# Graph network: adjacency build, GCN, GraphSAGE, GRU steps, decoder

A Trainium2 kernel in raw Bass, and a series of changes to it. Each change is traced through the code, then its result is given.

The kernel builds two dense adjacency tables in DRAM from 100000 edges: `W_adj` holds fp32 weights and `C_adj` holds fp16 edge counts. It runs the stages of `stage_list()` over 49 node chunks, grouped into 13 units of four chunks. PE multiplies, ACT and DVE move PSUM results into `unit_out`, `h_nm`, `h_fm` and `h_parts`, and GpSimd keeps some unit outputs in `x_nm`. A stage with `feeds` ends in an adjacency product over four sweeps: wide stages use fp32 features, and narrow stages use two fp16 parts that are scaled up first and scaled down on leaving PSUM for `sum_fm`. The SBUF buffers lie in one arena, and explicit semaphore counts, with offsets carried from stage to stage in `Bases`, order the engines.

## The inputs

The reference program's inputs, by name, type and shape:

~~~text
x: float32 [6250, 128]
src: int32 [100000]
dst: int32 [100000]
edge_attr_8: float32 [100000, 8]
edge_weight: float32 [100000]
L0_gnn_W1: float32 [128, 128]
L0_gnn_b1: float32 [128]
L0_gnn_W2: float32 [128, 128]
L0_gnn_b2: float32 [128]
L0_gnn_W3: float32 [128, 128]
L0_gnn_b3: float32 [128]
L0_gnn_Wl: float32 [128, 128]
L0_gnn_bl: float32 [128]
L1_gnn_W1_self: float32 [128, 128]
L1_gnn_W1_neigh: float32 [128, 128]
L1_gnn_b1: float32 [128]
L1_gnn_W2_self: float32 [128, 128]
L1_gnn_W2_neigh: float32 [128, 128]
L1_gnn_b2: float32 [128]
L2_gnn_enc_w1: float32 [128, 128]
L2_gnn_enc_b1: float32 [128]
L2_gnn_enc_w2: float32 [128, 128]
L2_gnn_enc_b2: float32 [128]
L2_gnn_conv_w: float32 [5, 128, 128]
L2_gnn_gru_wih: float32 [384, 128]
L2_gnn_gru_whh: float32 [384, 128]
L2_gnn_gru_bih: float32 [384]
L2_gnn_gru_bhh: float32 [384]
L2_gnn_dec_w1: float32 [128, 128]
L2_gnn_dec_b1: float32 [128]
L2_gnn_dec_w2: float32 [128, 128]
L2_gnn_dec_b2: float32 [128]
L3_gnn_W: float32 [128, 128]
L3_gnn_b: float32 [128]
~~~

## The kernel

This version passes the check below. Parts that the changes do not touch are left out, as marked.

~~~python
from contextlib import ExitStack, contextmanager
import concourse.bass as bass
from concourse import mybir
F32, BF16, F16 = mybir.dt.float32, mybir.dt.bfloat16, mybir.dt.float16
I32, U16 = mybir.dt.int32, mybir.dt.uint16
ALU, ACT, AX = mybir.AluOpType, mybir.ActivationFunctionType, mybir.AxisListType.X
ds = bass.ds
P = 128
D = 128
N = 6250
E = 100000
CHUNKS = -(-N // P)
NP = CHUNKS * P
TAIL = N - (CHUNKS - 1) * P
STEPS = 5
EPS = 1e-5
ARENA = 49000
EP = 125
TILES = E // EP
TB = 8
B = EP * TB
NB = E // B
DUMP = NP * NP
SPARE = 1024
KEY_BIT = 0x20000000
BANK = 512
UC = 4
UNITS = -(-CHUNKS // UC)
PAD = UNITS * UC
BLOCKS = UNITS
SWEEPS = ((0, 4, 0), (4, 3, 4), (7, 3, 0), (10, 3, 4))
SLOT = 4 * BANK
LAP = 8
LAPS = (CHUNKS - 1) // LAP
USED0 = LAP
LN_SCALE = 1024.0
WEIGHTS = ("W1", "W2", "W3T", "Wl", "W1s", "W1n", "W2s", "W2n", "E1T", "E2T", "D1T", "D2T", "L3W",
           "wihT0", "wihT1", "wihT2", "whhT0", "whhT1", "whhT2", "cT0", "cT1", "cT2", "cT3", "cT4")
ROWS = ("b1", "b2", "bl", "sb1", "sb2", "db2", "b4")
COLS = ("b3", "eb1", "eb2", "bi0", "bi1", "bi2", "bh0", "bh1", "bh2", "db1")
def block_width(b):
    return min(BANK, NP - b * BANK)
def walk(eng, lead, main, after):
    lead(0, 0)
    main(0, 0)
    with eng.Fori(0, (UNITS - 1) // 2) as i:
        for q in (1, 0):
            j = 2 * i + (2 - q)
            lead(j, q)
            after(2 * i + (1 - q), 1 - q)
            main(j, q)
    after(UNITS - 1, 0)
def nothing(j, q):
    pass
class Count:
    def __init__(self, eng, sem):
        self.eng, self.sem, self.n, self.over = eng, sem, 0, None
    def mark(self, ins):
        ins.then_inc(self.sem, 1)
        self.n += 1
    def value(self, back=0):
        n = self.n - back
        return n if self.over is None else self.over[0] * self.over[1] + n
    def wait(self, back=0):
        self.eng.wait_ge(self.sem, self.value(back))
    @contextmanager
    def loop(self, start, end, per):
        base = self.n
        with self.eng.Fori(start, end) as i:
            self.over, self.n = (i, per), base - start * per
            yield i
            assert self.n == base - start * per + per, (self.n, base, per)
        self.over, self.n = None, base + (end - start) * per
def carve(arena):
    at = [0]
    def take(parts, shape, dtype):
        size = 1
        for s in shape:
            size *= s
        words = -(-size * (2 if dtype in (BF16, F16, U16) else 4) // 32) * 8
        ap = arena[0:parts, at[0]:at[0] + words]
        at[0] += words
        assert at[0] <= arena.shape[1], at[0]
        if dtype != F32:
            ap = ap.bitcast(dtype)
        ap = ap[:, 0:size]
        if len(shape) > 1:
            names = "abcd"[:len(shape)]
            ap = ap.rearrange(f"p ({' '.join(names)}) -> p {' '.join(names)}",
                              **{n: s for n, s in zip(names, shape)})
        return ap
    return take, at
def build_adjacency(nc, io, sems, persist, take, psum):
# ... lines 94 to 103 left out
    V = take(EP, [TILES, 5], BF16)
# ... lines 105 to 122 left out
    with block:
# ... lines 124 to 156 left out
            def row(b, slot):
                act.dma_start(krow[:, slot, :].bitcast(I32),
                              rows[ds(b, 1), :].to_broadcast([EP, B])).then_inc(row_in[slot], 16)
# ... lines 160 to 168 left out
        def _(pool):
            for to, step in ((ramp, 0), (pcol, 1)):
                pool.iota(to, [[1, to.shape[1]]], base=0, channel_multiplier=step,
                          allow_small_or_imprecise_dtypes=True).then_inc(s["ramps"], 1)
            pool.iota(spare0, [[1, TB]], base=0, channel_multiplier=TB).then_inc(s["ramps"], 1)
            pool.memset(nudge, 0.0).then_inc(s["ramps"], 1)
            pool.wait_ge(s["ramps"], 4)
            for u in range(2):
                pool.wait_ge(w_zeroed[u], 16 * (CHUNKS // 2 + 1))
            add_batches(pool, W_adj, idx, wsum, F32, cell_slot, w_slot, nudge,
                        s["cell_set"], s["slot_filled"], s["w_added"])
        @block.vector
        def _(dve):
            step = Count(dve, s["dve_step"])
            def link(ins):
                step.mark(ins)
                step.wait()
# ... lines 186 to 211 left out
            def compare(b, slot, arrivals):
# ... lines 213 to 228 left out
                dve.wait_ge(s["hot_set"], b + 1)
                dve.tensor_tensor(ohv[:, slot], ohh[:, slot].unsqueeze(2).to_broadcast([EP, TB, 4, CHUNKS]),
                                  V[:, ds(b * TB, TB), 0:4].unsqueeze(3).to_broadcast([EP, TB, 4, CHUNKS]),
                                  ALU.mult).then_inc(s["equal_set"], 1)
            def merge(b, slot):
                dve.wait_ge(s["batch_counted"], b + 1)
                sums = psS[0:EP, slot, 0:TB * 5].rearrange("p (i c) -> p i c", c=5)
                at = ds(b * TB, TB)
                dve.tensor_reduce(wsum[:, at], sums[:, :, 0:3], AX, ALU.add)
                dve.tensor_copy(cnt[:, at], sums[:, :, 3])
                if not isinstance(b, int) or b >= 1:
                    dve.wait_ge(s["cell_set"], b)
                dve.tensor_scalar(mask, sums[:, :, 4], 0.0, -1.0, ALU.is_equal, ALU.mult).then_inc(s["merged"], 1)
                dve.wait_ge(s["merged"], 2 * b + 1)
                dve.tensor_tensor(mask, mask, flip[:, at], ALU.bitwise_and).then_inc(s["merged"], 1)
                dve.wait_ge(s["merged"], 2 * b + 2)
                dve.tensor_tensor(idx[:, at], mask, spare[:, at], ALU.bitwise_xor).then_inc(s["cell_set"], 1)
            compare(0, 0, 1)
            for b in range(3):
# ... lines 248 to 286 left out
def add_batches(pool, table, idx, values, dtype, cell_slot, value_slot, nudge, cell_set, slot_filled, added):
    idx16 = idx.bitcast(U16)
    slots16 = cell_slot.rearrange("p a b -> p (a b)").bitcast(U16)
    def batch(b, slot, first=False):
# ... lines 291 to 296 left out
        if not first:
            pool.wait_ge(added, 16 * TB * b)
        pool.tensor_tensor(nudge, nudge, nudge, ALU.add).then_inc(slot_filled, 1)
        pool.wait_ge(slot_filled, 3 * b + 3) if first else None
        for j in range(TB):
            pool.indirect_dma_start(table, bass.IndirectOffsetOnAxis(cell_slot[:, slot, j:j + 1], 0),
                                    value_slot[:, slot, j:j + 1], None, compute_op=ALU.add).then_inc(added, 16)
    batch(0, 0, True)
    batch(1, 1)
# ... lines 306 to 309 left out
def stage_list():
    stages = [("start", None, (True, None, True)), ("gcn", 0, (True, None, True)), ("gcn", 1, (True, None, True)),
              ("gcn", 2, (False, "ln", False)),
              ("sage", 0, None), ("split", 0, (False, 0, False)),
              ("sage", 1, None), ("encode", None, None), ("split", 1, (False, 1, False))]
    stages += [("gru", n, (False, 1, False)) for n in range(STEPS - 1)]
    return stages + [("gru", STEPS - 1, None), ("decode", None, (False, "ln", True)), ("last", None, None)]
class Bases:
    def __init__(self):
        self.products = self.read = self.seconds = 1
        self.features = self.inputs = self.gates = self.norms = 0
        self.used, self.sweep, self.selfs, self.sum_dve, self.sum_act = USED0, 0, 0, 0, 0
    def advance(self, name, arg, feeds):
        has = lambda *names: UNITS if name in names else 0
        self.products += has("gcn", "sage", "gru", "decode", "last", "encode")
        self.seconds += has("sage", "split", "decode", "encode") + (UNITS if (name, arg) in
                                                           [("gcn", 2)] + [("gru", n) for n in range(STEPS - 1)] else 0)
        self.features += UNITS if feeds else 0
        self.inputs += has("gcn", "sage", "last", "split")
        self.gates += has("gru")
        self.norms += UNITS if (name, arg) in (("gcn", 2), ("sage", 1)) or name in ("decode", "last") else 0
        self.read += has("gcn", "sage", "gru", "last")
def run_layers(nc, io, sems, persist, take, at, psum):
# ... lines 333 to 354 left out
    work = take(P, [UC, D], F32)
    weights = take(P, [len(WEIGHTS), D], F32)
    wt = {n: weights[:, i, :] for i, n in enumerate(WEIGHTS)}
    wih = weights[:, WEIGHTS.index("wihT0"):WEIGHTS.index("wihT0") + 3, :].rearrange("p w f -> p (w f)")
    rows = take(P, [len(ROWS), D], F32)
    row = {n: rows[:, i, :] for i, n in enumerate(ROWS)}
    cols = take(P, [len(COLS)], F32)
    col = {n: cols[:, i:i + 1] for i, n in enumerate(COLS)}
    br, bz = take(P, [1], F32), take(P, [1], F32)
    W3l, gates = take(P, [D], F32), take(P, [3 * D], F32)
    b3wide = unit_out[:, 0, 0, :]
    row3l = take(P, [D], F32)
    ident, ident16 = take(P, [P], F32), take(P, [P], F16)
    dinv_w, dinv_c, rdeg, dmask = (take(P, [PAD], F32) for _ in range(4))
    stats, meanvar = take(P, [UC, 6], F32), take(P, [UC, 2], F32)
    std, rstd = take(P, [UC], F32), take(P, [UC], F32)
    eps = take(P, [1], F32)
    extremes, peak, top_abs = take(P, [2], F32), take(P, [2], F32), take(P, [1], F32)
    expo, expo2 = take(P, [1], I32), take(P, [1], I32)
    up, down = take(P, [2], F32), take(P, [2], F32)
# ... lines 375 to 384 left out
    def unit(ap, j):
        return ap[:, ds(j * BANK, BANK)]
    def nodes(ap, j):
        return ap[:, ds(j * UC, UC), :]
    def bank_nm(b):
        return psum[:, b, :].rearrange("p (c f) -> p c f", f=D)
    block = nc.Block()
    with block:
        @block.gpsimd
        def _(pool):
            pool.memset(ident, 1.0).then_inc(s["ident_set"], 1)
            pool.memset(nudge, 0.0).then_inc(s["kept"], 1)
            pool.wait_ge(s["ident_set"], 1)
            pool.affine_select(out=ident, in_=ident, compare_op=ALU.is_equal, fill=0.0, base=0,
# ... lines 399 to 401 left out
            for k, (name, arg, feeds) in enumerate(stages):
                if (name, arg) in (("gcn", 2), ("sage", 1)) or name == "decode":
                    before = units_before(stages, k)
                    bias = {"gcn": row["sb2"], "sage": None, "decode": row["b4"]}[name]
                    def keep(j, q):
                        pool.wait_ge(s["unit_set"], j + (before + 1))
                        if bias is None:
                            ins = pool.tensor_copy(nodes(x_nm, j), unit_out[:, q])
                        else:
                            ins = pool.tensor_tensor(nodes(x_nm, j), unit_out[:, q],
                                                     bias.unsqueeze(1).to_broadcast([P, UC, D]), ALU.add)
                        ins.then_inc(s["kept"], 1)
                    walk(pool, nothing, keep, nothing)
                if name == "split":
# ... lines 416 to 420 left out
        def _(sp):
# ... lines 422 to 427 left out
            sp.dma_start(rows, io["rows"].rearrange("r f -> (r f)").unsqueeze(0).to_broadcast([P, len(ROWS) * D])
                         .rearrange("p (r f) -> p r f", f=D)).then_inc(s["loaded"], 16)
            sp.dma_start(cols, io["cols"]).then_inc(s["loaded"], 16)
            used, wide_before = USED0, True
            for _, _, feeds in stages:
# ... lines 433 to 444 left out
                    def load(c, slot):
                        sp.dma_start(ring[:, slot, 0:width], table[ds(c * P, P), c0:c0 + width]) \
                            .then_inc(landed[slot], 16)
# ... lines 448 to 457 left out
            with sp.Fori(0, UNITS - 1) as j:
                sp.wait_ge(s["unit_set"], j + (norms + 1))
                sp.dma_start(out[ds(j * BANK, BANK), :].rearrange("(c p) f -> p c f", p=P),
                             nodes(h_nm, j)).then_inc(s["out_written"], 16)
            sp.wait_ge(s["unit_set"], norms + UNITS)
            sp.dma_start(out[(CHUNKS - 1) * P:, :], h_nm[0:TAIL, CHUNKS - 1, :]).then_inc(s["out_written"], 16)
            sp.wait_ge(s["out_written"], 16 * UNITS)
        @block.tensor
        def _(pe):
# ... lines 467 to 469 left out
            pe.matmul(psum[:, 4, 0:D], wt["W3T"], wt["Wl"], start=True, stop=True).then_inc(s["products"], 1)
            pe.matmul(psum[:, 6, 0:D], wt["W3T"], wt["Wl"], start=True, stop=True).then_inc(s["seconds"], 1)
            pe.matmul(psum[:, 5, 0:D], b3wide, wt["Wl"], start=True, stop=True).then_inc(s["chunk_used"], USED0)
            for k, (name, arg, feeds) in enumerate(stages):
                if k:
# ... lines 475 to 477 left out
                def wait_read(j, behind):
                    if isinstance(j, int) and j < behind:
                        return
                    if name in ("encode", "decode"):
                        pe.wait_ge(s["new_set"], j + (base_new + 1 - behind))
                    else:
                        pe.wait_ge(s["products_read"], j + (base.read + 1 - behind))
# ... lines 485 to 518 left out
                def seconds(j, q):
                    def wait_second(behind):
                        if isinstance(j, int) and j < behind:
                            return
                        pe.wait_ge(s["seconds_read"], j + (base.seconds + 1 - behind))
# ... lines 524 to 536 left out
                    elif name == "encode":
                        wait_second(2)
                        pe.wait_ge(s["new_set"], j + (base_new + 1))
                        pe.matmul(psum[:, 6 + q, :], wt["E2T"], unit(sum_fm, j), start=True, stop=True) \
                            .then_inc(s["seconds"], 1)
                    elif name == "decode":
                        wait_second(2)
                        pe.wait_ge(s["new_set"], j + (base_new + 1))
                        for c in range(UC):
                            ins = pe.matmul(psum[:, 6 + q, c * D:(c + 1) * D], own_in[:, q, c * P:(c + 1) * P],
                                            wt["D2T"], start=True, stop=True)
                        ins.then_inc(s["seconds"], 1)
                    elif name == "gru" and feeds:
                        pe.wait_ge(s["unit_set"], j + (base_units + 1))
                        if not (isinstance(j, int) and j == UNITS - 1):
                            pe.wait_ge(s["gates_set"], 2 * j + (2 * base.gates + 3))
                        else:
                            wait_second(1)
                        for c in range(UC):
                            ins = pe.transpose(psum[:, 4, c * P:(c + 1) * P],
                                               unit_out[:, q].rearrange("p c f -> p (c f)")[:, c * P:(c + 1) * P], ident)
                        ins.then_inc(s["seconds"], 1)
                def chunk(c, slot, sweep, arrivals, begin=False, unit_of=None):
                    first, n, bank = SWEEPS[sweep]
# ... lines 561 to 574 left out
                def own_features(sweep):
                    first, n, bank = SWEEPS[sweep]
                    for c in range(first * UC, min((first + n) * UC, CHUNKS)):
                        to = psum[:, bank + c // UC - first, c % UC * P:c % UC * P + P]
                        for part in range(1 if wide else 2):
                            lhs = h_nm[:, c, :] if wide else h_parts[:, part, c * P:(c + 1) * P]
                            ins = pe.matmul(to, lhs, ident if wide else ident16, start=False, stop=False,
                                            skip_group_check=True)
                    ins.then_inc(s["selfs_added"], 1)
# ... lines 584 to 595 left out
                def run(i, half, c0):
                    for u in range(4):
                        c = c0 + u
                        need = (i * 2 + (half + (u == 3))) + (feat + 1)
                        chunk(c, 4 * half + u, 0, 16 * i + 16 * (laps + 1), False, need)
# ... lines 601 to 614 left out
                for sweep in range(len(SWEEPS)):
                    if sweep:
                        if sweep == 1:
                            pe.wait_ge(s["features_set"], feat + UNITS)
                            if (name, arg) == ("gcn", 2):
                                pe.wait_ge(s["seconds_read"], base.seconds + UNITS)
                        else:
                            pe.wait_ge(s["sum_dve"], base.sum_dve_before) if base.sum_dve_before else None
# ... lines 623 to 642 left out
        def _(act):
            base = Bases()
            act.wait_ge(s["loaded"], 80)
            act.activation(tick[:, 5:6], cols[:, 0:1], ACT.Copy).then_inc(s["seconds_read"], 1)
            act.activation(tick[:, 6:7], cols[:, 0:1], ACT.Copy).then_inc(s["new_set"], 1)
            act.activation(b3wide, col["b3"].to_broadcast([P, D]), ACT.Copy).then_inc(s["b3_spread"], 1)
            act.wait_ge(s["deg_set"], 2)
            act.activation(dinv_w, dinv_w, ACT.Sqrt).then_inc(s["deg_root"], 1)
            act.activation(dinv_c, dinv_c, ACT.Sqrt).then_inc(s["deg_root"], 1)
            for k, (name, arg, feeds) in enumerate(stages):
# ... lines 653 to 660 left out
                def lead(j, q):
                    if name in ("gcn", "sage", "last"):
                        if not isinstance(j, int):
                            act.wait_ge(s["products"], j + (base.products - 1))
                        if name == "sage":
                            act.activation(own_in[:, q], unit(h_fm, j), ACT.Copy)
                        act.activation(sum_in[:, q], unit(sum_fm, j), ACT.Copy).then_inc(s["inputs_set"], 1)
                    elif name == "split":
                        if not isinstance(j, int):
                            act.wait_ge(s["seconds"], j + (base.seconds - 1))
                        act.activation(sum_in[:, q], unit(h_fm, j), ACT.Copy).then_inc(s["inputs_set"], 1)
                    elif name == "gru":
                        act.wait_ge(s["probs_in"], 2 * j + (2 * base.gates + 1))
                        act.activation(gate_r, psum[:, 4, :], ACT.Sigmoid, bias=br).then_inc(s["gates_set"], 1)
                        act.wait_ge(s["probs_in"], 2 * j + (2 * base.gates + 2))
                        act.activation(gate_z, psum[:, 5, :], ACT.Sigmoid, bias=bz).then_inc(s["gates_set"], 1)
                def main(j, q):
                    if name == "encode":
                        act.wait_ge(s["products"], j + (base.products + 1))
                        act.activation(unit(sum_fm, j), psum[:, 4 + q, :], ACT.Relu, bias=col["eb1"]) \
                            .then_inc(s["new_set"], 1)
                    elif name == "decode":
                        act.wait_ge(s["products"], j + (base.products + 1))
                        if not isinstance(j, int):
                            act.wait_ge(s["seconds"], j + (base.seconds - 1))
                        act.activation(own_in[:, q], psum[:, 4 + q, :], ACT.Relu, bias=col["db1"]) \
                            .then_inc(s["new_set"], 1)
                    elif name == "gru":
                        act.wait_ge(s["products_read"], j + (base.read + 1))
                        act.activation(new_n, pre_n, ACT.Tanh, bias=col["bi2"]).then_inc(s["new_set"], 1)
                        act.wait_ge(s["unit_set"], j + (base_units + 1))
                        act.activation(unit(h_fm, j), unit_out[:, q].rearrange("p c f -> p (c f)"), ACT.Copy) \
                            .then_inc(s["kept"], 1)
                    if norm and name != "decode":
                        root(j)
                def root(j):
                    act.wait_ge(s["var_set"], j + (base.norms + 1))
                    act.activation(std, meanvar[:, :, 1], ACT.Sqrt, bias=eps).then_inc(s["std_set"], 1)
                def after(j, q):
                    if (name, arg) == ("gcn", 2) or name == "sage":
                        act.wait_ge(s["seconds"], j + (base.seconds + 1))
                        act.wait_ge(s["seconds_read"], j + base.seconds)
                        act.activation(tick[:, 7:8], cols[:, 0:1], ACT.Copy)
                        act.activation(unit(h_fm, j), psum[:, 6 + q if name == "gcn" else q, :], ACT.Copy) \
                            .then_inc(s["seconds_read"], 1)
                    elif name == "split" or (name == "gru" and feeds):
                        act.wait_ge(s["seconds"], j + (base.seconds + 1))
                        bank = 4 + q if name == "split" else 4
                        which = arg if name == "split" else 1
                        act.activation(unit(h_parts[:, 0, :], j), psum[:, bank, :], ACT.Copy,
                                       scale=up[:, which:which + 1]).then_inc(s["hi_set"], 1)
                    elif name == "encode":
                        act.wait_ge(s["seconds"], j + (base.seconds + 1))
                        act.activation(unit(h_fm, j), psum[:, 6 + q, :], ACT.Identity, bias=col["eb2"]) \
                            .then_inc(s["seconds_read"], 1)
                    elif name == "decode":
                        act.wait_ge(s["seconds_read"], j + (base.seconds + 1))
                        act.activation(work, work, ACT.Sigmoid).then_inc(s["hi_set"], 1)
                        root(j)
                    if wide and name in ("start", "gcn"):
                        act.wait_ge(s["features_set"], j + (base.features + 1))
                        last = isinstance(j, int)
                        for c in ((0,) if last else range(UC)):
                            slot = (LAP - 1, 0, 1, 2)[c] if q == 0 else (3, 4, 5, 6)[c]
                            act.wait_ge(s["chunk_used"], j * UC + (base.used + c - LAP + 1))
                            at_ = ds(j * UC + c, 1)
                            act.activation(chunk32[:, slot, :], h_nm[:, at_, :].rearrange("p a f -> p (a f)"),
                                           ACT.Copy).then_inc(s["chunk_set"], 1)
                walk(act, lead, main, after)
                if feeds:
                    for sweep, (first, n, bank) in enumerate(SWEEPS):
                        if wide and sweep:
                            act.wait_ge(s["chunk_used"], base.used)
                            act.activation(chunk32[:, LAP - 1, :], h_nm[:, 0, :], ACT.Copy).then_inc(s["chunk_set"], 1)
                            with act.Fori(0, LAPS) as i:
                                for u in range(LAP):
                                    act.wait_ge(s["chunk_used"], i * LAP + (base.used + u - LAP + 2))
                                    act.activation(chunk32[:, u, :],
                                                   h_nm[:, ds(i * LAP + (u + 1), 1), :].rearrange("p a f -> p (a f)"),
                                                   ACT.Copy).then_inc(s["chunk_set"], 1)
                        base.used += CHUNKS
                        base.selfs += feeds[2]
                        if not wide:
                            act.wait_ge(s["chunk_used"], base.used)
                            if feeds[2]:
                                act.wait_ge(s["selfs_added"], base.selfs)
                            scale = 1 / LN_SCALE if feeds[1] == "ln" else down[:, feeds[1]:feeds[1] + 1]
                            for b in range(0, n, 2):
                                c0, width = (first + b) * BANK, block_width(first + b)
                                act.activation(sum_fm[:, c0:c0 + width], psum[:, bank + b, 0:width], ACT.Copy,
                                               scale=scale).then_inc(s["sum_act"], 1)
                base.advance(name, arg, feeds)
                act.activation(tick[:, 0:1], tick[:, 0:1], ACT.Copy).then_inc(s["act_stage"], 1)
        @block.vector
        def _(dve):
            step = Count(dve, s["dve_step"])
            base = Bases()
            scales = 0
            def link(ins):
                step.mark(ins)
                step.wait()
            def spread(ap):
                return ap.unsqueeze(2).to_broadcast([P, UC, D])
            def along(r):
                return r.unsqueeze(1).to_broadcast([P, UC, D])
# ... lines 766 to 773 left out
            link(dve.tensor_scalar(rdeg[:, now], deg[:, 3, :], 1.0, None, ALU.max))
            link(dve.reciprocal(rdeg[:, now], rdeg[:, now]))
            dve.tensor_scalar(deg[:, 3, :], deg[:, 3, :], 1.0, None, ALU.add)
            link(dve.tensor_scalar(deg[:, 0, :], deg[:, 0, :], 1.0, None, ALU.add))
            dve.wait_ge(s["loaded"], 80)
            dve.tensor_tensor(br, col["bi0"], col["bh0"], ALU.add)
            dve.tensor_tensor(bz, col["bi1"], col["bh1"], ALU.add)
            link(dve.tensor_scalar(dmask[:, now], deg[:, 0, :], 0.0, None, ALU.is_gt))
            dve.wait_ge(s["ident_set"], 2)
            link(dve.tensor_copy(ident16, ident))
            dve.tensor_scalar(dinv_w[:, now], deg[:, 0, :], 1e-34, None, ALU.max).then_inc(s["deg_set"], 1)
            dve.tensor_scalar(dinv_c[:, now], deg[:, 3, :], 1e-34, None, ALU.max).then_inc(s["deg_set"], 1)
            dve.wait_ge(s["deg_root"], 2)
            link(dve.reciprocal(dinv_c[:, now], dinv_c[:, now]))
            link(dve.reciprocal(dinv_w[:, now], dinv_w[:, now]))
            link(dve.tensor_tensor(dinv_w[:, now], dinv_w[:, now], dmask[:, now], ALU.mult))
            dve.wait_ge(s["chunk_used"], USED0)
            dve.tensor_copy(W3l, psum[:, 4, 0:D]).then_inc(s["products_read"], 1)
            link(dve.tensor_tensor(row3l, psum[:, 5, 0:D], row["bl"], ALU.add))
            for k, (name, arg, feeds) in enumerate(stages):
                if k:
                    dve.wait_ge(s["act_stage"], k)
                    dve.wait_ge(s["dve_stage"], k)
                wide = feeds is not None and feeds[0]
                base_units, base_new = units_before(stages, k), new_before(stages, k)
                kept = 1 + UNITS * sum(((n, a) in (("gcn", 2), ("sage", 1)) or n in ("decode", "gru"))
                                   for n, a, _ in stages[:k])
                dve.wait_ge(s["kept"], kept)
                def normalise(to):
                    for c in range(UC):
                        ins = dve.bn_stats(stats[:, c, :], work[:, c, :])
                    link(ins)
                    dve.tensor_copy(tick[:, 2:3], tick[:, 1:2])
                    for c in range(UC - 1):
                        dve.bn_aggr(meanvar[:, c, :], stats[:, c, :])
                    dve.bn_aggr(meanvar[:, UC - 1, :], stats[:, UC - 1, :]).then_inc(s["var_set"], 1)
                    dve.wait_ge(s["std_set"], norm_at[0])
                    link(dve.reciprocal(rstd, std))
                    for c in range(UC):
                        ins = dve.tensor_scalar(to(c), work[:, c, :], meanvar[:, c, 0:1], rstd[:, c:c + 1],
                                                ALU.subtract, ALU.mult)
                    ins.then_inc(s["unit_set"], 1)
                norm_at = [None]
                def two_parts(of, j):
                    hi, lo = (h_parts[:, p_, :].rearrange("p (c f) -> p c f", f=D)[:, ds(j * UC, UC), :]
                              for p_ in range(2))
                    link(dve.tensor_scalar(hi, of, LN_SCALE, None, ALU.mult))
                    dve.scalar_tensor_tensor(out=lo, in0=of, scalar=LN_SCALE, in1=hi, op0=ALU.mult,
                                             op1=ALU.subtract).then_inc(s["features_set"], 1)
                    dve.wait_ge(s["features_set"], j + (base.features + 1))
                def out_free(j, seconds_of=True, kept_of=True):
                    if isinstance(j, int) and j < 2:
                        return
                    if seconds_of:
                        dve.wait_ge(s["seconds"], j + (base.seconds - 1))
                    if kept_of:
                        dve.wait_ge(s["kept"], j + (kept - 1))
                def main(j, q):
                    at_ = lambda c: ds(j * UC + c, 1)
                    norm_at[0] = j + (base.norms + 1)
                    if name == "start":
                        dve.tensor_tensor(nodes(h_nm, j), nodes(x_nm, j), spread(dinv_w[:, ds(j * UC, UC)]),
                                          ALU.mult).then_inc(s["features_set"], 1)
                    elif name == "gcn" and arg < 2:
                        dve.wait_ge(s["products"], j + (base.products + 1))
# ... lines 839 to 845 left out
                        dve.scalar_tensor_tensor(out=nodes(h_nm, j), in0=work, scalar=0.0,
                                                 in1=spread(dinv_w[:, ds(j * UC, UC)]), op0=ALU.max,
                                                 op1=ALU.mult).then_inc(s["features_set"], 1)
                        dve.wait_ge(s["features_set"], j + (base.features + 1))
                    elif name in ("gcn", "last"):
# ... lines 851 to 859 left out
                        if name == "last":
                            normalise(lambda c: h_nm[:, at_(c), :].rearrange("p a f -> p (a f)"))
                            dve.wait_ge(s["unit_set"], j + (base_units + 1))
                        else:
                            out_free(j)
                            normalise(lambda c: unit_out[:, q, c, :])
                            dve.wait_ge(s["unit_set"], j + (base_units + 1))
                            two_parts(unit_out[:, q], j)
                    elif name == "sage":
# ... lines 869 to 875 left out
                        link(ins)
                        dve.tensor_tensor(work, work, own, ALU.add).then_inc(s["products_read"], 1)
                        dve.wait_ge(s["products_read"], j + (base.read + 1))
                        if arg == 0:
                            out_free(j, kept_of=False)
                            dve.tensor_scalar(unit_out[:, q], work, 0.0, None, ALU.max).then_inc(s["unit_set"], 1)
                        else:
                            out_free(j)
                            normalise(lambda c: unit_out[:, q, c, :])
                        dve.wait_ge(s["unit_set"], j + (base_units + 1))
                    elif name == "gru":
                        dve.wait_ge(s["products"], j + (base.products + 1))
                        dve.wait_ge(s["gates_set"], 2 * j + (2 * base.gates + 1))
                        link(dve.scalar_tensor_tensor(out=pre_n, in0=psum[:, 6, :], scalar=col["bh2"], in1=gate_r,
                                                      op0=ALU.add, op1=ALU.mult))
                        dve.wait_ge(s["gates_set"], 2 * j + (2 * base.gates + 2))
                        dve.tensor_tensor(pre_n, pre_n, psum[:, 7, :], ALU.add).then_inc(s["products_read"], 1)
                        dve.wait_ge(s["new_set"], j + (base_new + 1))
                        link(dve.tensor_tensor(diff, unit(h_fm, j), new_n, ALU.subtract))
# ... lines 895 to 897 left out
                        if feeds:
                            dve.tensor_tensor(to, diff, new_n, ALU.add).then_inc(s["unit_set"], 1)
                        else:
                            link(dve.tensor_tensor(diff, diff, new_n, ALU.add))
                            dve.tensor_scalar(to, diff, 0.0, None, ALU.max).then_inc(s["unit_set"], 1)
                        dve.wait_ge(s["unit_set"], j + (base_units + 1))
                def after(j, q):
                    if name == "split" or (name == "gru" and feeds):
                        dve.wait_ge(s["hi_set"], j + (hi_before(stages, k) + 1))
                        bank = 4 + q if name == "split" else 4
                        which = arg if name == "split" else 1
                        dve.scalar_tensor_tensor(out=unit(h_parts[:, 1, :], j), in0=psum[:, bank, :],
                                                 scalar=up[:, which:which + 1], in1=unit(h_parts[:, 0, :], j),
                                                 op0=ALU.mult, op1=ALU.subtract).then_inc(s["seconds_read"], 1)
                        dve.wait_ge(s["seconds_read"], j + (base.seconds + 1))
                        dve.tensor_copy(tick[:, 3:4], tick[:, 1:2]).then_inc(s["features_set"], 1)
                    elif name == "decode":
                        norm_at[0] = j + (base.norms + 1)
                        dve.wait_ge(s["seconds"], j + (base.seconds + 1))
                        dve.tensor_tensor(work, bank_nm(6 + q), along(row["db2"]), ALU.add) \
                            .then_inc(s["seconds_read"], 1)
                        dve.wait_ge(s["hi_set"], j + (hi_before(stages, k) + 1))
                        link(dve.tensor_tensor(work, work, nodes(x_nm, j), ALU.add))
                        out_free(j, seconds_of=False)
                        normalise(lambda c: unit_out[:, q, c, :])
                        dve.wait_ge(s["unit_set"], j + (base_units + 1))
                        link(dve.tensor_tensor(work, unit_out[:, q], spread(dinv_c[:, ds(j * UC, UC)]), ALU.mult))
                        two_parts(work, j)
                if name == "split":
                    scales += 1
                    link(dve.tensor_reduce(extremes[:, 0:1], h_fm[:, 0:NP], AX, ALU.max))
                    dve.tensor_reduce(extremes[:, 1:2], h_fm[:, 0:NP], AX, ALU.min).then_inc(s["ext_set"], 1)
                    dve.wait_ge(s["peak_set"], scales)
                    link(dve.tensor_reduce(top_abs, peak, AX, ALU.max))
                    if arg == 1:
                        link(dve.tensor_scalar(top_abs, top_abs, 1.0, None, ALU.max))
                    link(dve.tensor_scalar(expo, top_abs.bitcast(I32), 23, None, ALU.logical_shift_right))
                    link(dve.tensor_scalar(expo, expo, -1.0, 268.0, ALU.mult, ALU.add))
                    link(dve.tensor_scalar(expo, expo, 240.0, None, ALU.min))
                    link(dve.tensor_scalar(expo2, expo, -1.0, 254.0, ALU.mult, ALU.add))
                    dve.tensor_scalar(up[:, arg:arg + 1].bitcast(I32), expo, 23, None, ALU.logical_shift_left)
                    link(dve.tensor_scalar(down[:, arg:arg + 1].bitcast(I32), expo2, 23, None,
                                           ALU.logical_shift_left))
                    dve.tensor_copy(tick[:, 4:5], tick[:, 1:2]).then_inc(s["consts_set"], 1)
                per = marks_per_unit(name, arg, feeds)
                start_n = step.n
                main(0, 0)
                first_marks = step.n - start_n
                with step.loop(0, (UNITS - 1) // 2, 2 * per) as i:
# ... lines 947 to 954 left out
                if feeds:
                    for sweep, (first, n, bank) in enumerate(SWEEPS):
                        if sweep == 0 and (name, arg) in NEXT_GRU:
                            dve.wait_ge(s["probs_set"], NEXT_GRU[name, arg] + 1)
                            dve.tensor_copy(gates, psum[:, 7, 0:3 * D])
                        base.used += CHUNKS
                        base.selfs += feeds[2]
                        dve.wait_ge(s["chunk_used"], base.used)
                        if feeds[2]:
                            dve.wait_ge(s["selfs_added"], base.selfs)
                        scale = 1 / LN_SCALE if feeds[1] == "ln" else \
                            None if feeds[1] is None else down[:, feeds[1]:feeds[1] + 1]
                        for b in range(0, n) if wide else range(1, n, 2):
                            c0, width = (first + b) * BANK, block_width(first + b)
                            if wide:
                                ins = dve.tensor_copy(sum_fm[:, c0:c0 + width], psum[:, bank + b, 0:width])
                            else:
                                ins = dve.tensor_scalar(sum_fm[:, c0:c0 + width], psum[:, bank + b, 0:width], scale,
                                                        None, ALU.mult)
                            ins.then_inc(s["sum_dve"], 1)
                base.advance(name, arg, feeds)
                dve.tensor_copy(tick[:, 1:2], tick[:, 1:2]).then_inc(s["dve_stage"], 1)
NEXT_GRU = {("split", 1): 0} | {("gru", n): n + 1 for n in range(STEPS - 1)}
def units_before(stages, k):
    return UNITS * sum((n, a) == ("gcn", 2) or n in ("sage", "gru", "decode") for n, a, _ in stages[:k])
def new_before(stages, k):
    return 1 + UNITS * sum(n in ("encode", "gru", "decode") for n, _, _ in stages[:k])
def hi_before(stages, k):
    return UNITS * sum(n in ("split", "decode") or (n == "gru" and f is not None) for n, _, f in stages[:k])
def marks_per_unit(name, arg, feeds):
    if name == "gcn":
        return 3 if arg == 2 else 0
    return {"start": 0, "sage": 3 if arg == 1 else 1, "last": 2, "split": 0, "encode": 0,
            "gru": 3 if feeds else 4, "decode": 5}[name]
def gnn_kernel(nc, io):
    with ExitStack() as ctx:
        arena = ctx.enter_context(nc.sbuf_tensor("arena", [P, ARENA], F32))
        psum = ctx.enter_context(nc.psum_tensor("psum", [P, 8, BANK], F32))
        def sems(name):
            return ctx.enter_context(nc.semaphore(name))
        take, at = carve(arena)
        persist = dict(idx=take(EP, [TILES], I32), cnt=take(EP, [TILES], F16), deg=take(P, [4, CHUNKS], F32))
        top = at[0]
        build_adjacency(nc, io, sems, persist, take, psum)
        at[0] = top
        run_layers(nc, io, sems, persist, take, at, psum)
def kernel(**inputs):
# ... lines 1002 to 1024 left out
    io = {n: nc.dram_tensor(f"in_{n}", v.shape, mybir.dt.from_np(v.dtype), kind="ExternalInput").ap()
          for n, v in arrays.items()}
    io["out"] = nc.dram_tensor("out", (N, D), F32, kind="ExternalOutput").ap()
    io["W_adj"] = nc.dram_tensor("W_adj", (DUMP + SPARE, 1), F32, kind="Internal").ap()
    io["C_adj"] = nc.dram_tensor("C_adj", (DUMP + SPARE, 1), F16, kind="Internal").ap()
    io["keys"] = nc.dram_tensor("keys", (NB, EP, TB), I32, kind="Internal").ap()
# ... lines 1031 to 1034 left out
~~~

## The check

Each version is built for the chip and then run in the instruction-level simulator with its race detector on. The run must end, and the outputs must be finite and agree with the reference within bounds. A version can fail by a data race (a PSUM bank conflict among them), a semaphore race, a deadlock, NaN or inf, wrong values, a read of memory that it has not written, or a refusal by the build. The simulator fills memory that was never written with NaN and refuses most reads of bytes that still belong to an earlier tile.

## Change 1, to the kernel above

~~~diff
--- before.py
+++ after.py
@@ -699,8 +699,6 @@
                 def after(j, q):
                     if (name, arg) == ("gcn", 2) or name == "sage":
                         act.wait_ge(s["seconds"], j + (base.seconds + 1))
-                        act.wait_ge(s["seconds_read"], j + base.seconds)
-                        act.activation(tick[:, 7:8], cols[:, 0:1], ACT.Copy)
                         act.activation(unit(h_fm, j), psum[:, 6 + q if name == "gcn" else q, :], ACT.Copy) \
                             .then_inc(s["seconds_read"], 1)
                     elif name == "split" or (name == "gru" and feeds):
~~~

In ACT's `after`, for `("gcn", 2)` and `sage`, the change removes the wait on `seconds_read` and the small activation into `tick[:, 7:8]` that preceded the copy into `h_fm`. Two things are to be checked: whether `seconds_read` reaches each count only once the matching PSUM copy is complete, and whether `lead`'s read of `unit(h_fm, j)` into `own_in` is finished before `after` overwrites that unit.

In `sage` 0 `base.seconds` is 14: 1 from the opening plus 13 from `("gcn", 2)`. Each copy carries `.then_inc(s["seconds_read"], 1)` itself. The Trainium skill's page "PSUM — Partial Sum Buffer" states that an increment on an engine instruction fires at its completion and that ScalarE's queue is strict FIFO. DVE raises `seconds_read` only in its `split`, feeding `gru` and `decode` branches, so here the 13 copies alone take it from 14 to 27, in unit order. Neighbouring copies write different columns, `ds(j * BANK, BANK)`, and read alternating banks, so they need no wait between them.

`lead(j)` reads `unit(h_fm, j)` into `own_in[:, q]`, then issues the `sum_in[:, q]` copy that raises `inputs_set`. These are the inputs of unit j's products. DVE adds `own` to `work`, waits for `products_read`, and writes `unit_out[:, q]` under `unit_set`; the second PE pass of unit j works on that output. `after(j)` still waits for `seconds` at `j + (base.seconds + 1)`, which is 15 for unit 0. The overwrite therefore follows the read through PE and DVE. In `("gcn", 2)`, `lead` has no such read.

Verdict: it passes the check.

Result: the version passed the check.

## Change 2, on top of change 1

~~~diff
--- before.py
+++ after.py
@@ -669,11 +669,6 @@
                         if not isinstance(j, int):
                             act.wait_ge(s["seconds"], j + (base.seconds - 1))
                         act.activation(sum_in[:, q], unit(h_fm, j), ACT.Copy).then_inc(s["inputs_set"], 1)
-                    elif name == "gru":
-                        act.wait_ge(s["probs_in"], 2 * j + (2 * base.gates + 1))
-                        act.activation(gate_r, psum[:, 4, :], ACT.Sigmoid, bias=br).then_inc(s["gates_set"], 1)
-                        act.wait_ge(s["probs_in"], 2 * j + (2 * base.gates + 2))
-                        act.activation(gate_z, psum[:, 5, :], ACT.Sigmoid, bias=bz).then_inc(s["gates_set"], 1)
                 def main(j, q):
                     if name == "encode":
                         act.wait_ge(s["products"], j + (base.products + 1))
@@ -686,6 +681,12 @@
                         act.activation(own_in[:, q], psum[:, 4 + q, :], ACT.Relu, bias=col["db1"]) \
                             .then_inc(s["new_set"], 1)
                     elif name == "gru":
+                        if not isinstance(j, int):
+                            act.wait_ge(s["unit_set"], j + base_units)
+                        act.wait_ge(s["probs_in"], 2 * j + (2 * base.gates + 1))
+                        act.activation(gate_r, psum[:, 4, :], ACT.Sigmoid, bias=br).then_inc(s["gates_set"], 1)
+                        act.wait_ge(s["probs_in"], 2 * j + (2 * base.gates + 2))
+                        act.activation(gate_z, psum[:, 5, :], ACT.Sigmoid, bias=bz).then_inc(s["gates_set"], 1)
                         act.wait_ge(s["products_read"], j + (base.read + 1))
                         act.activation(new_n, pre_n, ACT.Tanh, bias=col["bi2"]).then_inc(s["new_set"], 1)
                         act.wait_ge(s["unit_set"], j + (base_units + 1))
@@ -796,7 +797,6 @@
                 base_units, base_new = units_before(stages, k), new_before(stages, k)
                 kept = 1 + UNITS * sum(((n, a) in (("gcn", 2), ("sage", 1)) or n in ("decode", "gru"))
                                    for n, a, _ in stages[:k])
-                dve.wait_ge(s["kept"], kept)
                 def normalise(to):
                     for c in range(UC):
                         ins = dve.bn_stats(stats[:, c, :], work[:, c, :])
~~~

The change moves the `gru` gate activations from ACT's `lead` to `main` behind a `unit_set` wait, and drops DVE's stage-opening wait on `kept`. Two things are to be checked: whether GpSimd's reads of `unit_out` in `keep` finish before DVE's first writes in a later stage, and whether the `gates_set` count PE awaits in `seconds` is reachable before ACT's `after` blocks on `seconds`.

In `("gcn", 2)` GpSimd's `keep(12, 0)` reads `unit_out[:, 0]`, adds `row["sb2"]` and raises `kept` to 14: one from the `nudge` memset and 13 from the units. DVE's last wait on `kept` in that stage is `out_free(12)`, at 12 + 1 - 1 = 12, which covers units up to 10. In `sage` 0 the variable `kept` is 14, but the line that awaited it is gone. Unit 0 calls `out_free(j, kept_of=False)`, which returns at once for j < 2, and DVE then writes `unit_out[:, 0]` with `ALU.max`. The remaining opening waits, on `act_stage` and `dve_stage`, count ACT and DVE. The write races with GpSimd's read of unit 12, and on a chip it could spoil `x_nm`.

The second place holds another fault. For unit 0 of `gru` 0, PE's `seconds` awaits `gates_set` at 2 * 0 + 3 = 3. ACT's `main(0)` supplies 2, and the third comes from `main(1)`, which `walk` puts after `after(0)`. That call blocks on `seconds`, which PE raises only after its wait: a deadlock. `sage` 0 runs five stages before `gru` 0, so the race is met first.

Verdict: it fails with a data race.

Result: the version failed with a data race.

~~~text
RaceCondition: Single-core race (core 0)
WRITE(arena) without proper synchronization with prior op READ(arena) which is Pool instruction #2226, but this WRITE is only synchronized with Pool instructions through #2224.
Prior Instruction I-1961 :  PL TensorTensor out=[dt.float32@arena_set:R[Pool_tmp_1970][[49000, 128], [1, 512]]] in=[dt.float32@arena_set+41848:[[49000, 128], [1, 512]], dt.float32@arena_set+46968:[[49000, 128], [0, 4], [1, 128]]] op=AluOpType.add  update:S[l_kept]++1
[cut]
~~~

## Change 3, to the kernel above

~~~diff
--- before.py
+++ after.py
@@ -33,6 +33,7 @@
 LAP = 8
 LAPS = (CHUNKS - 1) // LAP
 USED0 = LAP
+HALF = 0.5
 LN_SCALE = 1024.0
 WEIGHTS = ("W1", "W2", "W3T", "Wl", "W1s", "W1n", "W2s", "W2n", "E1T", "E2T", "D1T", "D2T", "L3W",
            "wihT0", "wihT1", "wihT2", "whhT0", "whhT1", "whhT2", "cT0", "cT1", "cT2", "cT3", "cT4")
@@ -235,7 +236,7 @@
                 sums = psS[0:EP, slot, 0:TB * 5].rearrange("p (i c) -> p i c", c=5)
                 at = ds(b * TB, TB)
                 dve.tensor_reduce(wsum[:, at], sums[:, :, 0:3], AX, ALU.add)
-                dve.tensor_copy(cnt[:, at], sums[:, :, 3])
+                dve.tensor_scalar(cnt[:, at], sums[:, :, 3], HALF, None, ALU.mult)
                 if not isinstance(b, int) or b >= 1:
                     dve.wait_ge(s["cell_set"], b)
                 dve.tensor_scalar(mask, sums[:, :, 4], 0.0, -1.0, ALU.is_equal, ALU.mult).then_inc(s["merged"], 1)
@@ -744,7 +745,7 @@
                             act.wait_ge(s["chunk_used"], base.used)
                             if feeds[2]:
                                 act.wait_ge(s["selfs_added"], base.selfs)
-                            scale = 1 / LN_SCALE if feeds[1] == "ln" else down[:, feeds[1]:feeds[1] + 1]
+                            scale = 1 / (HALF * LN_SCALE) if feeds[1] == "ln" else down[:, feeds[1]:feeds[1] + 1]
                             for b in range(0, n, 2):
                                 c0, width = (first + b) * BANK, block_width(first + b)
                                 act.activation(sum_fm[:, c0:c0 + width], psum[:, bank + b, 0:width], ACT.Copy,
@@ -780,7 +781,7 @@
             dve.tensor_tensor(bz, col["bi1"], col["bh1"], ALU.add)
             link(dve.tensor_scalar(dmask[:, now], deg[:, 0, :], 0.0, None, ALU.is_gt))
             dve.wait_ge(s["ident_set"], 2)
-            link(dve.tensor_copy(ident16, ident))
+            link(dve.tensor_scalar(ident16, ident, HALF, None, ALU.mult))
             dve.tensor_scalar(dinv_w[:, now], deg[:, 0, :], 1e-34, None, ALU.max).then_inc(s["deg_set"], 1)
             dve.tensor_scalar(dinv_c[:, now], deg[:, 3, :], 1e-34, None, ALU.max).then_inc(s["deg_set"], 1)
             dve.wait_ge(s["deg_root"], 2)
@@ -934,7 +935,7 @@
                     link(dve.tensor_scalar(expo, top_abs.bitcast(I32), 23, None, ALU.logical_shift_right))
                     link(dve.tensor_scalar(expo, expo, -1.0, 268.0, ALU.mult, ALU.add))
                     link(dve.tensor_scalar(expo, expo, 240.0, None, ALU.min))
-                    link(dve.tensor_scalar(expo2, expo, -1.0, 254.0, ALU.mult, ALU.add))
+                    link(dve.tensor_scalar(expo2, expo, -1.0, 255.0, ALU.mult, ALU.add))
                     dve.tensor_scalar(up[:, arg:arg + 1].bitcast(I32), expo, 23, None, ALU.logical_shift_left)
                     link(dve.tensor_scalar(down[:, arg:arg + 1].bitcast(I32), expo2, 23, None,
                                            ALU.logical_shift_left))
@@ -962,7 +963,7 @@
                         dve.wait_ge(s["chunk_used"], base.used)
                         if feeds[2]:
                             dve.wait_ge(s["selfs_added"], base.selfs)
-                        scale = 1 / LN_SCALE if feeds[1] == "ln" else \
+                        scale = 1 / (HALF * LN_SCALE) if feeds[1] == "ln" else \
                             None if feeds[1] is None else down[:, feeds[1]:feeds[1] + 1]
                         for b in range(0, n) if wide else range(1, n, 2):
                             c0, width = (first + b) * BANK, block_width(first + b)
~~~

The change halves the edge counts in `cnt` and the identity in `ident16`, and doubles the scales, `down` and the `"ln"` constant, that evacuate narrow-stage sums. Two things are to be checked: whether every use of the halved `cnt` and `ident16` ends in a sum that one of the doubled scales multiplies, and whether `expo2` encodes exactly twice the inverse of `up` over the whole range of `expo`.

`merge` writes `cnt`, the fp16 values that belong to `C_adj`; halving an integer count moves only its exponent, so fp16 sums of them lose nothing. `wsum`, which goes to `W_adj`, is untouched. The degrees have four rows, like the four columns `V[:, ds(b * TB, TB), 0:4]` that `ohv` spreads, so they come from `V` and not from `cnt`. `own_features` picks `ident if wide else ident16`, so the halved identity enters only narrow sums, where `C_adj` is halved alike. Both `h_parts` go through the same factor. Narrow sums leave PSUM on ACT for even b and on DVE for odd b. With `"ln"`, both now use 1 / (0.5 * 1024) = 1/512; otherwise both use `down`. Wide stages keep `ident` and a plain copy.

`up` has exponent field `expo` and equals 2^(expo - 127). `down` has 255 - expo and equals 2^(128 - expo), so their product is 2, which cancels the half. A finite `top_abs` has a field from 0 to 254, so `expo` lies between 14 and 240, and `expo2` between 15 and 241. Those are all normal fp32 exponents, and every doubling is exact.

Verdict: it passes the check.

Result: the version passed the check.

## Change 4, to the kernel above

~~~diff
--- before.py
+++ after.py
@@ -934,7 +934,7 @@
                     link(dve.tensor_scalar(expo, top_abs.bitcast(I32), 23, None, ALU.logical_shift_right))
                     link(dve.tensor_scalar(expo, expo, -1.0, 268.0, ALU.mult, ALU.add))
                     link(dve.tensor_scalar(expo, expo, 240.0, None, ALU.min))
-                    link(dve.tensor_scalar(expo2, expo, -1.0, 254.0, ALU.mult, ALU.add))
+                    link(dve.tensor_scalar(expo2, expo, -1.0, 255.0, ALU.mult, ALU.add))
                     dve.tensor_scalar(up[:, arg:arg + 1].bitcast(I32), expo, 23, None, ALU.logical_shift_left)
                     link(dve.tensor_scalar(down[:, arg:arg + 1].bitcast(I32), expo2, 23, None,
                                            ALU.logical_shift_left))
~~~

The change raises the constant from which `expo2` is computed in the `split` stages from 254.0 to 255.0, so the exponent written into `down` is one higher. Two things are to be checked: whether `down` undoes exactly the factor that `up` and the adjacency product put into the PSUM sums, and whether `sum_fm` reaches the following `sage` and `gru` stages at the magnitude their weights expect.

`expo` goes into the exponent field of `up`, giving 2^(expo - 127). ACT and DVE multiply the features by `up` to form the two halves of `h_parts`. `cnt` is a plain copy of the counts, `dve.tensor_copy(cnt[:, at], sums[:, :, 3])`, so the adjacency product adds no factor of its own, and PSUM holds `up` times the neighbour sum. The new `expo2` is 255 - expo, so `down` is 2^(128 - expo). The product of the two is 2^1, where 254 gives 2^0. Both evacuations, `scale=scale` on ACT and `ALU.mult` on DVE, therefore store twice the neighbour sum in `sum_fm`.

Which stages read it follows from `feeds`. `("split", 0)` feeds `sage` 1; `("split", 1)` and the first four `gru` stages feed the five `gru` stages. The `"ln"` stages keep their constant, so their scaling is right. In `sage` 1, `lead` copies the doubled `sum_fm` into `sum_in`, while `own_in` comes from the unscaled `h_fm`. The sum with `own` is then weighted wrongly, and normalising it cannot undo that. The `gru` stages pass their doubled sums on through `Sigmoid` and `Tanh` five times. The output is far from the reference.

Verdict: it gives wrong values.

Result: the version gave wrong values.

~~~text
output 0 (6250, 128): relative error 3.032e-01 (under 2e-2 is asked for); farthest at (3595, 27): -0.505675733089447 for -1.775768756866455
~~~
